# A change to a kernel

A Trainium2 kernel in raw Bass. Each change is traced through the code before it is run; then its result is given, and at the end why.

## The kernel

This version passes the check below. Parts that the changes do not touch are left out, as marked.

~~~python
from contextlib import ExitStack
import concourse.bass as bass
from concourse import mybir
ALU = mybir.AluOpType
ACT = mybir.ActivationFunctionType
F32 = mybir.dt.float32
BF16 = mybir.dt.bfloat16
F16 = mybir.dt.float16
U32 = mybir.dt.uint32
I32 = mybir.dt.int32
AX = mybir.AxisListType
P = 128
BIG = 1e30
EPS = 1e-5
def flamingo_block(nc, x_d, ctx_d, gx_d, gf_d, gate_d, exp_d, out_d):
    B, T, C = x_d.shape
    S = ctx_d.shape[1]
    E = gate_d.shape[0]
    CH = C // P
    NT = B * T // P
    GT = 4
    NG = NT // GT
    GW = GT * P
    GB = NG // B
    ORDER = [b * GB + g for g in (0, GB - 1, 1, GB - 2) for b in range(B)]
    SM = P
    SR = S - SM
    H = S // 2
    assert S == 2 * H and GB == 4
    UNITS = [(b, g // 2, g) for g in (0, 3, 1, 2) for b in range(B)]
    UNITS += [(b, h, g) for h, g in ((0, 2), (1, 1)) for b in range(B)]
    UNITS += [(b, h, g) for h, g in ((0, 3), (1, 0)) for b in range(B)]
    NU = len(UNITS)
    NB = 32
    W = T // NB
# ... lines 36 to 38 left out
    NS = H + NB - 1
    PAD = NB
    HP = 80
    GP = 96
    HG = GP + E
# ... lines 44 to 55 left out
    TB = NT // B
    KT = K * TB
    JT = KT + E - 1
    assert B == 2 and T >= P
    NX = GT
    UX = 4
    UY = 8
    UP = 2
    AHEAD = 11
    SEQ = [(0, j) for j in range(AHEAD)]
# ... lines 66 to 70 left out
    IDS, PARTS = 1, 3
    SETS = IDS + PARTS + 1
    LAST = E + 1
    G = E + 1
    x2_d = [nc.dram_tensor(f"x2_rows{b}", (T, C), F32, kind="Internal").ap() for b in range(B)]
    dist_d = nc.dram_tensor("dist_rows", (ROWS, T), F32, kind="Internal").ap()
    stop_d = nc.dram_tensor("stops", (P, NS), F32, kind="Internal").ap()
    with ExitStack() as ctx:
        def sb(name, shape, dt=F32):
            return ctx.enter_context(nc.sbuf_tensor(name, shape, dt))
        def sem(name):
            return ctx.enter_context(nc.semaphore(name))
        psum = ctx.enter_context(nc.psum_tensor("psum", [P, 8, 512], F32))
        x = sb("tokens", [P, NT, C])
        big = sb("big", [P, CH, B * T])
# ... lines 86 to 92 stand in the diff
        half = NT * C // 2
        lows, highs = flat[:, 0:half].bitcast(BF16), flat[:, half:2 * half].bitcast(BF16)
        mflat = lows[:, 0:NS * TW]
# ... lines 96 to 120 left out
        turnm, turnr = early[:, 0:HP], early[:, HP:2 * HP]
# ... lines 122 to 125 left out
        (cls, size, per, base, leave, inner, edge, outer, blk, sign, offs, offj, starts, inlane, jv, jcol) = (
            lv[:, k:k + 1] for k in range(16))
        last = sb("last_rows", [P, NB])
        flips = sb("flips", [P, P // 2])
        aab = sb("aab", [P, B])
# ... lines 131 to 136 left out
        gmean = sb("gate_means", [P, 1])[64:64 + E, :]
        stops = flat[:, half + (2 * NS + 1) * TW // 2:half + (2 * NS + 1) * TW // 2 + NS]
        xg = prow[GP:HG, :].bitcast(F32)
        gw = prow[64:64 + E, :].bitcast(F32)[:, 0:C]
# ... lines 141 to 148 left out
        ident = sb("ident", [P, P])
        ones = sb("ones", [1, P])
        am = sb("am", [P, B, C])
        ar = sb("ar", [P, B, C])
        SA = H + HG
        aTf = sb("aT", [P, max(B * CH * SA, C + JT * KT // 2 + K * TB * E)])
        aT = aTf[:, 0:B * CH * SA].rearrange("p (b c n) -> p b c n", b=B, c=CH)
        junk = aTf[:, 0:C]
        aam = sb("aam", [P, B])
        aar = sb("aar", [SR, B])
        auxs = sb("aux", [P, NT])
        sm = sb("sm", [P, B, 3, C + G], BF16)
        srs = sb("srs", [SR3, B, C + G], BF16)
        eps = sb("eps", [P, 1])
        gates = sb("gates", [P, 2])
        tgates = sb("tgates", [P, 2])
        stagef = sb("stage", [P, 2 * GT * C])
        stage = stagef[:, :].rearrange("p (h k c) -> p h k c", h=2, k=GT)
        x2 = stagef[:, :].rearrange("p (n c) -> p n c", c=C)
        st6 = sb("st6", [P, NT, 6])
        mv = sb("mv", [P, NT, 2])
# ... lines 170 to 178 stand in the diff
        stopr = work[:, 0:2, :].rearrange("p k c -> p (k c)")[:, 0:2 * (P + 160)].rearrange("p (k r) -> p k r", k=2)
        dsq, dst = work[:, 0:2, :], work[:, 2:4, :]
        gwT = sb("gwT", [P, CH, G])
        sc = sb("sc", [P, 4, NT])
        ssq, sd2 = bb, auxs
        rs2 = sb("rs2", [P, NT])
        nm2 = sb("nm2", [P, NT])
        af, rf = (a[:, :, :].rearrange("p b c -> p (b c)") for a in (am, ar))
        xgs = rf[:, 0:NT * E].rearrange("p (t e) -> p t e", e=E)
        ug = rf[:, NT * E:NT * E + TB * G].rearrange("p (t e) -> p t e", e=G)
        logit, seen = (
            rf[:, NT * E + TB * G + k * TB * E:NT * E + TB * G + (k + 1) * TB * E]
            .rearrange("p (t e) -> p t e", e=E) for k in range(2))
        order = rf[:, NT * E + TB * G + 2 * TB * E:NT * E + TB * G + 3 * TB * E].rearrange("p (e t) -> p e t", e=E)
        tops = rf[:, NT * E + TB * G + 3 * TB * E:NT * E + TB * G + 3 * TB * E + 3 * TB].rearrange(
# ... lines 194 to 214 left out
        sl = NT * E + TB * G + 3 * TB * E + 3 * TB
# ... lines 216 to 227 left out
        scale = sb("tile_shares", [P, B, JT])
        earlier = sb("earlier", [P, P], BF16)
        onesq = sb("onesq", [P, P], BF16)
# ... lines 231 to 243 left out
        def sets_of(b):
            at = 24 if b == 0 else 8
# ... lines 246 to 248 left out
        s_x = [sem(f"x_in{g}") for g in range(NG)]
        s_ctx = sem("ctx_in")
        s_ctr = sem("ctx_rest_in")
        s_gates = sem("gates_in")
        s_pad = sem("pads_out")
        s_const = sem("consts")
        s_pc = sem("pool_chain")
        s_vc = sem("dve_chain")
        s_ac = sem("act_chain")
        s_zero = sem("rest_rows_zeroed")
        s_ctxv = sem("ctx_parts")
        s_aab = sem("ctx_norms_turned")
        s_aTz = sem("ctxT_tail_zeroed")
# ... lines 262 to 264 left out
        s_aT = sem("ctxT_copied")
        s_stat = sem("stats")
        s_std = sem("std")
        s_xn = sem("xn")
        s_bb = sem("bb")
        s_tr = sem("tr")
# ... lines 271 to 276 stand in the diff
        s_do = [sem(f"dist_out{i}") for i in range(2)]
        s_dr = [sem(f"dist_chunk{i}") for i in range(DR)]
# ... lines 279 to 295 left out
        s_gin = sem("gate_in")
        s_late = sem("late_consts")
        s_gc = sem("gate_centred")
        s_gt2 = sem("gate_turned")
        s_gwc = sem("gateT_copied")
# ... lines 301 to 304 left out
        s_xgr = sem("x_gate_rows")
# ... lines 306 to 349 left out
        s_out = [sem(f"tokens_stored{g}") for g in range(NG)]
        block = ctx.enter_context(nc.Block())
        x_v = x_d.rearrange("b (g k p) c -> (b g) p k c", k=GT, p=P)
        out_v = out_d.rearrange("b (g k p) c -> (b g) p k c", k=GT, p=P)
# ... lines 354 to 356 left out
        def skewed(b, h, s0, n):
            row = seg(b, h) - (NB - 1) + s0
            at = dist_d[row:row + n, (NB - 1) * W:NB * W]
            return bass.AP(at.tensor, at.offset, [[T - W, NB], [T, n], [1, W]])
        def tile_of(t):
            return x[:, bass.ds(t, 1), :].rearrange("p o c -> p (o c)")
        def column_of(a, t, j):
# ... lines 364 to 370 stand in the diff
        AR = len(RING)
        SQUARED = [[], [], [16, 17], [18, 19], [20, 21], [22, 23], [24, 25], [26, 27, 28], [29, 30, 31]]
# ... lines 373 to 379 left out
        def _(sp):
            for g in ORDER:
                sp.dma_start(x[:, GT * g:GT * g + GT, :], x_v[g]).then_inc(s_x[g], 16)
            sp.wait_ge(s_const, CONSTS)
            for k in range(2 * B + 1):
                sp.dma_start(dist_d[k * SEG:k * SEG + PAD, :], bigtile[:, :]).then_inc(s_pad, 16)
            def distances_out(u):
                b, h, g = UNITS[u]
                at = (GB - 1 - g if h else g) * GW
                sp.wait_ge(s_dd, u + 1)
                sp.dma_start(dist_d[seg(b, h):seg(b, h) + HP, at:at + GW], dst[0:HP, u % 2, :]).then_inc(s_do[u % 2], 16)
# ... lines 391 to 405 left out
            sp.wait_ge(s_xn, GT * 7)
# ... lines 407 to 422 left out
            for h in range(2):
                for b in range(B):
                    q = (2 * h + b) * NB
                    at = stop_d[q:q + 1, 0 if h else NB - 1:NS]
# ... lines 427 to 445 left out
        def _(pool):
            nc.gpsimd.memset(ar[0:SR3, :, :], 0.0).then_inc(s_zero, 1)
            nc.gpsimd.memset(ident[:, :], 0.0).then_inc(s_pc, 1)
            for a in (turnm, turnr, flips, last):
                nc.gpsimd.memset(a[:, :], 0.0).then_inc(s_pc, 1)
            nc.gpsimd.memset(ones[:, :], 1.0).then_inc(s_const, 1)
            nc.gpsimd.memset(zeros[:, :], 0.0).then_inc(s_const, 1)
            nc.gpsimd.memset(onesq[:, :], 1.0).then_inc(s_pc, 1)
            nc.gpsimd.iota(lanei[:, 0:1], [[0, 1]], base=0, channel_multiplier=1).then_inc(s_const, 1)
            nc.gpsimd.iota(counting[:, :], [[1, W + 1]], base=1, channel_multiplier=0,
                           allow_small_or_imprecise_dtypes=True).then_inc(s_const, 1)
            nc.gpsimd.iota(thirds[:, :], [[-3, THIRDS]], base=0, channel_multiplier=1,
                           allow_small_or_imprecise_dtypes=True).then_inc(s_const, 1)
            nc.gpsimd.iota(lane[:, :], [[0, 1]], base=0, channel_multiplier=1,
                           allow_small_or_imprecise_dtypes=True).then_inc(s_const, 1)
            nc.gpsimd.iota(stripe[:, :], [[1, P]], base=0, channel_multiplier=0,
                           allow_small_or_imprecise_dtypes=True).then_inc(s_const, 1)
            nc.gpsimd.iota(full[:, :], [[P, TB]], base=0, channel_multiplier=0,
                           allow_small_or_imprecise_dtypes=True).then_inc(s_const, 1)
            nc.gpsimd.iota(tiles[:, :], [[1, JT]], base=0, channel_multiplier=0,
                           allow_small_or_imprecise_dtypes=True).then_inc(s_const, 1)
            pool.wait_ge(s_pc, 6)
            nc.gpsimd.affine_select(out=turnm[:, :], in_=turnm[:, :], compare_op=ALU.not_equal, fill=1.0,
                                    base=1 - S, pattern=[[1, HP]], channel_multiplier=1).then_inc(s_const, 1)
            nc.gpsimd.affine_select(out=turnr[:, :], in_=turnr[:, :], compare_op=ALU.not_equal, fill=1.0,
                                    base=1 - SR, pattern=[[1, HP]], channel_multiplier=1).then_inc(s_const, 1)
            for b in range(B):
                cols = flips[:, b * NB:(b + 1) * NB]
                nc.gpsimd.affine_select(out=cols, in_=cols, compare_op=ALU.not_equal, fill=1.0,
                                        base=1 - P // 2 - (b + 1) * NB, pattern=[[1, NB]],
                                        channel_multiplier=1).then_inc(s_const, 1)
            for q in range(2 * B):
                if q:
                    pool.wait_ge(s_pc, 6 + q)
                nc.gpsimd.affine_select(out=last[:, :], in_=last[:, :], compare_op=ALU.not_equal, fill=1.0,
                                        base=1 - (q + 1) * NB, pattern=[[1, NB]], channel_multiplier=1).then_inc(
                    s_pc if q < 2 * B - 1 else s_const, 1)
            nc.gpsimd.affine_select(out=earlier[:, :], in_=onesq[:, :], compare_op=ALU.is_gt, fill=0.0, base=0,
# ... lines 484 to 489 stand in the diff
                           allow_small_or_imprecise_dtypes=True).then_inc(s_late, 1)
            nc.gpsimd.iota(down[:, :], [[-1, E]], base=E, channel_multiplier=0,
                           allow_small_or_imprecise_dtypes=True).then_inc(s_late, 1)
            nc.gpsimd.memset(gwT[:, :, E], 1.0 / C).then_inc(s_late, 1)
            def weights(e):
                if e >= 2:
                    pool.wait_ge(s_wt, CH * (e - 1))
                pool.dma_start(stage[:, e % 2, :, :], exp_v[e]).then_inc(s_w[e % 2], 16)
            pool.wait_ge(s_tr, CH * NG)
            weights(0)
            weights(1)
            pool.wait_ge(s_xn, NT)
            pool.wait_ge(s_ctx, 16)
            pool.wait_ge(s_ctr, 48)
            pool.wait_ge(s_ac, 2 * B)
            pool.wait_ge(s_aT, 2 * B)
            n = 0
            for k in range(3):
                nc.gpsimd.tensor_copy(sm[:, :, k, 0:C], am[:, :, :]).then_inc(s_ctxv, 1)
                n += 1
                pool.wait_ge(s_ctxv, n)
                for p0, p1 in (((0, SR3),), ((32, 64), (64, SR3)), ((64, SR3),))[k]:
                    nc.gpsimd.tensor_copy(srs[p0:p1, :, 0:C], ar[p0:p1, :, :]).then_inc(s_ctxv, 1)
                    n += 1
                    pool.wait_ge(s_ctxv, n)
                if k < 2:
                    p0 = (0, 64)[k]
                    nc.gpsimd.tensor_tensor(am[:, :, :], am[:, :, :], sm[:, :, k, 0:C], ALU.subtract).then_inc(s_ctxv, 1)
                    pool.wait_ge(s_ctxv, n + 1)
                    nc.gpsimd.tensor_tensor(ar[p0:SR3, :, :], ar[p0:SR3, :, :], srs[p0:SR3, :, 0:C],
                                            ALU.subtract).then_inc(s_ctxv, 1)
# ... lines 521 to 592 left out
            def tokens_out(g):
                pool.wait_ge(s_x1, GT * (g + 1))
                pool.dma_start(out_v[g], x[:, GT * g:GT * g + GT, :]).then_inc(s_out[g], 16)
# ... lines 596 to 611 left out
        def _(v):
            chain = [0]
            def link(ins):
# ... lines 615 to 622 stand in the diff
            link(v.memset(edge, BIG))
            for q in range(2 * B):
                link(v.memset(edge[q * NB:q * NB + NB - 1, :], 0.0))
# ... lines 626 to 634 left out
            link(v.memset(offj[P // 2:P, :], float(T - 1)))
            v.memset(side[:, :], 0.0)
            for q in range(2 * B):
                v.memset(inner[q * NB:q * NB + 1, :], 0.0)
                link(v.memset(outer[q * NB:q * NB + 1, :], BIG))
# ... lines 640 to 645 stand in the diff
            link(v.tensor_reduce(cls, third[:, :], AX.X, ALU.add))
            link(v.scalar_tensor_tensor(cls, cls, -3.0, thirds[:, 0:1], ALU.mult, ALU.add))
# ... lines 648 to 653 left out
            link(v.tensor_scalar(base, size, CODE, None, ALU.mult))
            link(v.reciprocal(per, size))
            link(v.tensor_scalar(lanei[:, 1:2], lanei[:, 0:1], NB - 1, None, ALU.bitwise_and))
            link(v.tensor_copy(blk, lanei[:, 1:2]))
            link(v.tensor_scalar(blk, blk, -float(W), float(W * (NB - 1)), ALU.mult, ALU.add))
# ... lines 659 to 661 left out
            link(v.tensor_scalar(codes[:, 1:W1 + 1], counting[:, :], CODE, size, ALU.add, ALU.mult))
            link(v.tensor_scalar(col2[:, :], counting[:, 0:W], blk, 2.0, ALU.add, ALU.mult))
# ... lines 664 to 702 stand in the diff
            link(v.tensor_scalar(dedge, dedge, edge, None, ALU.add))
            for s in range(NS):
# ... lines 705 to 715 left out
                if s - RR >= H - 1:
                    v.wait_ge(s_mk, s - RR - (H - 1) + 1)
# ... lines 718 to 728 left out
            def fill(i):
# ... lines 730 to 802 left out
            v.tensor_tensor(xgs[:, :, :], psum[:, 2, 0:NT * E].rearrange("p (t e) -> p t e", e=E),
                            spread(std[:, 0:1], [[1, NT], [0, E]]), ALU.mult).then_inc(s_xgs, 1)
# ... lines 805 to 810 left out
            for k in range(2):
                ins = v.tensor_copy(stopr[:, k, 160:160 + SR3].rearrange("p (j r) -> p j r", j=3)[:, :, 0:SR],
                                    spread(stopr[:, k, SM:SM + 1], [[0, 3], [1, SR]]))
            ins.then_inc(s_sr, 1)
# ... lines 815 to 820 left out
            link(v.tensor_scalar(limits[:, 1, :, :, :], limits[:, 0, :, :, :], float(HT), None, ALU.subtract))
            def cells(b, half):
                n = 2 * (2 * b + half)
                cols = slice(half * HT, (half + 1) * HT)
# ... lines 825 to 828 left out
                    v.tensor_scalar(held[:, k, :], ticks[:, :], low[:, k, b:b + 1], high[:, k, b:b + 1],
                                    ALU.max, ALU.min).then_inc(s_held, 1)
# ... lines 831 to 836 stand in the diff
            def lnk(ins):
                ln[0] += 1
                ins.then_inc(s_gt, 1)
                v.wait_ge(s_gt, ln[0])
            def add_context(t):
                if t % GT == 0:
                    v.wait_ge(s_x[t // GT], 32)
                v.wait_ge(s_e, t + 1)
                v.scalar_tensor_tensor(x[:, t, :], psum[:, bank(t), :], tgates[:, 0:1], x[:, t, :],
                                       ALU.mult, ALU.add).then_inc(s_x1, 1)
            def scales(b):
                ts = slice(b * TB, (b + 1) * TB)
                v.wait_ge(s_sd2, b + 1)
                lnk(v.reciprocal(rs2[:, ts], sd2[:, ts]))
                v.tensor_tensor(sc[:, 0, ts], sc[:, 0, ts], rs2[:, ts], ALU.mult).then_inc(s_dif, 1)
            def choose(b):
                ts = slice(b * TB, (b + 1) * TB)
# ... lines 854 to 859 left out
                v.scalar_tensor_tensor(nm2[:, ts], ug[:, :, E], -1.0, mv[:, ts, 0], ALU.mult,
                                       ALU.subtract).then_inc(s_m2, 1)
# ... lines 862 to 939 left out
            def lay_shares(b):
                ts = slice(b * TB, (b + 1) * TB)
# ... lines 942 to 956 left out
                for m in range(PARTS):
                    ins = v.tensor_tensor(sets[:, IDS + m, :, :], sets[:, SETS - 1, :, :],
# ... lines 959 to 1007 left out
        def _(act):
            act.dma_start(gw[:, :], gate_d).then_inc(s_gin, 16)
            act.dma_start(am[:, :, :], ctx_d[:, 0:SM, :].rearrange("b p c -> p b c")).then_inc(s_ctx, 16)
            act.wait_ge(s_zero, 1)
            for k in range(3):
                act.dma_start(ar[32 * k:32 * k + SR, :, :],
# ... lines 1014 to 1034 stand in the diff
                if i == 0:
# ... lines 1036 to 1075 stand in the diff
                                     bias=(aab if h else aam)[0:HP, b:b + 1]).then_inc(s_dq, 1)
                act.wait_ge(s_dq, u + 1)
                if u >= 2:
# ... lines 1079 to 1095 stand in the diff
                act.wait_ge(s_cgw, 1)
                got = psum[0:G, 3, 0:B * S]
                nc.scalar.mul(cgT[:, :, 0:SM], got.rearrange("p (b r) -> p b r", b=B)[:, :, 0:SM],
                              tgates[0:G, 0:1]).then_inc(s_cgc, 1)
                for b in range(B):
                    rest = psum[0:G, 3, b * S + SM:b * S + SM + 1]
                    nc.scalar.mul(cgT[:, b, SM:SM + SR3].rearrange("p (k r) -> p k r", k=3)[:, :, 0:SR],
                                  bass.AP(rest.tensor, rest.offset, [rest.ap[0], [0, 3], [1, SR]]),
                                  tgates[0:G, 0:1]).then_inc(s_cgc, 1)
            def ctx_gate_rows():
                act.wait_ge(s_cg, 2)
                for to, n, at in ((cgx, P, 320), (cgr, SR3, 352)):
                    nc.scalar.mul(to[:, :, :].rearrange("p b e -> p (b e)"), psum[0:n, 3, at:at + B * G],
                                  -0.5).then_inc(s_cgc, 1)
            def expert_in(n):
                act.wait_ge(s_wt, n + 1)
                nc.scalar.copy(expT[:, n // CH, n % CH, :], psum[:, n % 2, :]).then_inc(s_wc, 1)
            def table(c):
                s0, s1 = c * CS, min((c + 1) * CS, NS)
                act.wait_ge(s_tabp, c + 1)
                nc.scalar.activation(itab[:, s0:s1, 2:W + 2],
                                     psum[:, 5 + c % 2, 0:(s1 - s0) * W].rearrange("p (s w) -> p s w", w=W),
                                     ACT.Relu, scale=size).then_inc(s_tabc, 1)
            def keep_last(s):
                m = s - (H - 1)
                act.wait_ge(s_row, s + 1)
                if m >= MR:
                    act.wait_ge(s_mm, 2 * (m - MR + 1))
                nc.scalar.mul(mrow[:, m % MR, :], rring[:, s % RR, 1:W1], last[:, m:m + 1]).then_inc(s_mk, 1)
            act.wait_ge(s_xn, NT)
# ... lines 1126 to 1131 stand in the diff
                table(c)
                if c == CG_AT:
                    ctx_gate()
                if c == CG_AT + 1:
                    ctx_gate_rows()
                if c < E:
                    for n in range(CH):
                        expert_in(CH * c + n)
            def lane_numbers():
# ... lines 1141 to 1146 stand in the diff
                    act.wait_ge(s_sq, t)
                if t % TB == 0:
                    act.wait_ge(s_m2, t // TB + 1)
                nc.scalar.activation(junk, x[:, t, :], ACT.Square, bias=nm2[:, t:t + 1],
                                     accum_out=ssq[:, t:t + 1]).then_inc(s_sq, 1)
            def root(b):
                ts = slice(b * TB, (b + 1) * TB)
                act.wait_ge(s_sq, (b + 1) * TB)
                nc.scalar.activation(sd2[:, ts], ssq[:, ts], ACT.Sqrt, scale=1.0 / C,
                                     bias=eps[:, 0:1]).then_inc(s_sd2, 1)
            def centred(t):
# ... lines 1158 to 1161 left out
                nc.scalar.activation(x2[:, t % NX, :], x[:, t, :], ACT.Identity, bias=nm2[:, t:t + 1]).then_inc(s_xn2, 1)
            def shares(b):
                act.wait_ge(s_dif, b + 1)
                ts = slice(b * TB, (b + 1) * TB)
                nc.scalar.activation(sc[:, 1, ts], sc[:, 0, ts], ACT.Exp).then_inc(s_gte, 1)
# ... lines 1167 to 1178 left out
            def copy_in(n):
# ... lines 1180 to 1182 left out
                nc.scalar.copy(xinT[:, n % UX, :, :].rearrange("p c n -> p (c n)"), psum[:, n % UP, :]).then_inc(s_yc, 1)
            def copy_out(n):
# ... lines 1185 to 1188 left out
                if n >= UY:
                    was, i = SEQ[n - UY]
                    act.wait_ge(s_add[was], 16 * (i + 1))
                nc.scalar.mul(yout(n), psum[:, UP + n % UP, :], scale[:, b, j:j + 1]).then_inc(s_ye, 1)
# ... lines 1193 to 1207 left out
                    shares(1)
        @block.tensor
# ... lines 1210 to 1216 stand in the diff
                a, cnt = (am, SM) if r == 0 else (ar, SR)
# ... lines 1218 to 1238 stand in the diff
                    if i:
                        pe.wait_ge(s_tra, CH * (i - 1) + c + 1)
                    for k in range(GT):
# ... lines 1242 to 1277 stand in the diff
                e, c = n // CH, n % CH
                if c == 0:
# ... lines 1280 to 1282 left out
                for k in range(GT):
                    ins = nc.tensor.transpose(psum[:, n % 2, k * P:(k + 1) * P],
                                              stage[:, e % 2, k, c * P:(c + 1) * P], ident[:, :])
                ins.then_inc(s_wt, 1)
            def table(c):
# ... lines 1288 to 1292 left out
                to = psum[:, 5 + c % 2, 0:n * W].rearrange("p (s w) -> p s w", w=W)
                one = columns[:, :]
                nc.tensor.matmul(to, eye[:, 0, :], bass.AP(one.tensor, one.offset, [one.ap[0], [0, n], [1, W]]),
                                 start=True, stop=False)
                nc.tensor.matmul(to, eye[:, 1, :], ups[:, c % GR, 0:n, :], start=False, stop=False)
                nc.tensor.matmul(to, eye[:, 2, :], mtab[:, s0:s1, 2:W + 2], start=False, stop=True).then_inc(s_tabp, 1)
# ... lines 1299 to 1305 left out
            def ctx_gate():
                pe.wait_ge(s_late, 4)
                pe.wait_ge(s_gwc, B + 1)
                pe.wait_ge(s_dq, NU)
                for b in range(B):
                    for h in range(2):
                        for c in range(CH):
                            rows = aT[:, b, c, 0:H] if h == 0 else aT[:, b, c, H:S][:, ::-1]
                            ins = nc.tensor.matmul(psum[0:G, 3, b * S + h * H:b * S + (h + 1) * H], gwT[:, c, :], rows,
                                                   start=(c == 0), stop=(c == CH - 1))
                ins.then_inc(s_cg, 1)
            def ctx_gate_turn():
                pe.wait_ge(s_cgc, 3)
                for b in range(B):
                    nc.tensor.transpose(psum[:, 3, 320 + b * G:320 + (b + 1) * G], cgT[:, b, 0:SM], ident[0:G, 0:G])
                    ins = nc.tensor.transpose(psum[0:SR3, 3, 352 + b * G:352 + (b + 1) * G], cgT[:, b, SM:SM + SR3],
                                              ident[0:G, 0:G])
                ins.then_inc(s_cg, 1)
            def x_gate(t):
                ins = nc.tensor.transpose(psum[:, 2, t * E:(t + 1) * E], xg[:, t * P:(t + 1) * P],
# ... lines 1326 to 1472 left out
_OUTS = [((2, 2048, 512), 'float32')]
# ... lines 1474 to 1489 left out
    got = tuple(r.results[0][f"out_{i}_dram"] for i in range(len(_OUTS)))
    return got[0]
~~~

## The check

Each version is built for the chip and then run in the instruction-level simulator with its race detector on. The run must end, and the outputs must be finite and agree with the reference within bounds. A version can fail by a data race, a semaphore race, a deadlock, NaN or inf, wrong values, a read of memory that it has not written, or a refusal by the build. The simulator fills memory that was never written with NaN and refuses most reads of bytes that still belong to an earlier tile. The race detector takes semaphore waits and drains, with what follows from them, as order. Queue order serves between TensorE's matmuls and transposes, except in the row-tile case below; on another engine it does not order a compute instruction's write after an earlier compute instruction's read, whatever the distance. It also counts as data races, when nothing orders them, two engines on one PSUM bank and 32-partition quadrant, reads included; two matmuls from different row tiles of one tiling mode into one bank and quadrant; and two Pool instructions in which different Q7 cores both read or both write the same 16 partitions, the cores being counted from each operand's start partition. A wait on an engine's compute instruction covers its earlier compute instructions. Most reads of SBUF or PSUM bytes last written under another tensor's name are refused, padding included.

## Change 1, to the kernel above

~~~diff
--- before.py
+++ after.py
@@ -86,7 +86,9 @@
         xT = big
         expT = big[:, :, :].rearrange("p c n -> p (c n)").rearrange("p (e c d) -> p e c d", e=E, c=CH)
         prow = sb("prow", [P, 2 * B * T], BF16)
-        bbrow = prow[0:3, 0:B * T]
+        BK = 3 * B * GT
+        bbT = prow[0:BK, 0:NG // 2 * P].rearrange("p (j n) -> p j n", n=P)
+        pick = prow[0:BK, NG // 2 * P:NG // 2 * P + B * GT * HP].rearrange("p (k m) -> p k m", m=HP)
         pmain = prow[:, 0:B * T].rearrange("p (b t) -> p b t", b=B)
         prest = prow[:, B * T:2 * B * T].rearrange("p (b t) -> p b t", b=B)
         flat = x[:, :, :].rearrange("p t c -> p (t c)")
@@ -170,9 +172,8 @@
         std = sb("std", [P, NT])
         rstd = sb("rstd", [P, NT])
         bb = sb("bb", [P, NT])
-        bb3 = sb("bb_pieces", [P, NT, 3])
-        bbp = sb("bb_piece", [P, 3, GT], BF16)
-        one3 = sb("one3", [3, HG], BF16)
+        bb3 = sb("bb_pieces", [P, NG // 2, BK])
+        bbp = sb("bb_piece", [P, 3, B, GT], BF16)
         work = sb("work", [P, 4, GW])
         tmpq = work[:, 2, 0:3 * NS].rearrange("p (k s) -> p k s", k=3)
         held = work[:, 2:4, :].rearrange("p k c -> p (k c)").bitcast(F16).rearrange("p (k c) -> p k c", k=2)
@@ -271,6 +272,7 @@
         s_tra = sem("tr_copied")
         s_bbp = sem("bb_rows")
         s_bbr = sem("bb_rows_copied")
+        s_pick = sem("bb_pick_set")
         s_d2 = sem("d2")
         s_dq = sem("dq")
         s_dd = sem("dd")
@@ -364,7 +366,7 @@
             return a[:, bass.ds(t, 1), j:j + 1].rearrange("p o c -> p (o c)")
         left = [min(q + 1, NB - 1) for q in range(NB)]
         right = [max(q - 1, 0) for q in range(NB)]
-        CONSTS = 19
+        CONSTS = 17
         TR = (0, 1, 5, 6)
         CG_AT = 0
         RING = (4, 5, 0, 1, 2, 3)
@@ -484,6 +486,13 @@
                                     pattern=[[1, P]], channel_multiplier=-1).then_inc(s_const, 1)
             nc.gpsimd.affine_select(out=ident[:, :], in_=ident[:, :], compare_op=ALU.not_equal, fill=1.0, base=0,
                                     pattern=[[-1, P]], channel_multiplier=1).then_inc(s_const, 1)
+            one = onesq[0:BK, 0:1]
+            nc.gpsimd.affine_select(out=pick, in_=bass.AP(one.tensor, one.offset, [one.ap[0], [0, B * GT], [0, HP]]),
+                                    compare_op=ALU.is_ge, fill=0.0, base=0, pattern=[[-3, B * GT], [0, HP]],
+                                    channel_multiplier=1).then_inc(s_pick, 1)
+            pool.wait_ge(s_pick, 1)
+            nc.gpsimd.affine_select(out=pick, in_=pick, compare_op=ALU.is_ge, fill=0.0, base=2,
+                                    pattern=[[3, B * GT], [0, HP]], channel_multiplier=-1).then_inc(s_pick, 1)
             nc.gpsimd.iota(ticks[:, :], [[1, HT]], base=0, channel_multiplier=0,
                            allow_small_or_imprecise_dtypes=True).then_inc(s_late, 1)
             nc.gpsimd.iota(numbers[:, :, :], [[0, K], [P, TB]], base=0, channel_multiplier=1,
@@ -615,8 +624,6 @@
                 chain[0] += 1
                 ins.then_inc(s_vc, 1)
                 v.wait_ge(s_vc, chain[0])
-            v.memset(one3[:, 0:HP], 1.0).then_inc(s_const, 1)
-            v.memset(one3[:, HP:HG], 0.0).then_inc(s_const, 1)
             v.memset(eps[:, :], EPS).then_inc(s_eps, 1)
             v.memset(bigtile[:, :], BIG).then_inc(s_const, 1)
             v.memset(aT[:, :, :, S:SA], 0.0).then_inc(s_aTz, 1)
@@ -640,6 +647,44 @@
             for q in range(2 * B):
                 b = q % B
                 v.memset(side[q * NB:(q + 1) * NB, b:b + 1], 1.0)
+            def stats(i, ks):
+                g = ORDER[i]
+                v.wait_ge(s_x[g], 16)
+                for k in ks:
+                    ins = v.bn_stats(st6[:, GT * g + k, :], x[:, GT * g + k, :])
+                if ks[-1] == GT - 1:
+                    link(ins)
+                    for k in range(GT):
+                        v.bn_aggr(mv[:, GT * g + k, :], st6[:, GT * g + k, :]).then_inc(s_stat, 1)
+            def norm(i):
+                g = ORDER[i]
+                sl = slice(GT * g, GT * g + GT)
+                v.wait_ge(s_std, i + 1)
+                link(v.reciprocal(rstd[:, sl], std[:, sl]))
+                if i >= 2:
+                    v.wait_ge(s_tr, CH * (i - 1))
+                for k in range(GT):
+                    t = GT * g + k
+                    v.tensor_scalar(stage[:, i % 2, k, :], x[:, t, :], mv[:, t, 0:1], rstd[:, t:t + 1],
+                                    ALU.subtract, ALU.mult).then_inc(s_xn, 1)
+            def by_batch(a):
+                return a.rearrange("p (b t) -> p b t", b=B)
+            def squared_norms(j):
+                ts = slice(GT * ORDER[2 * j], GT * ORDER[2 * j] + GT)
+                var = mv[:, :, :].rearrange("p (b t) k -> p b t k", b=B)[:, :, ts, 1]
+                rs, aux, bbs = by_batch(rstd[:, :])[:, :, ts], by_batch(auxs[:, :])[:, :, ts], by_batch(bb[:, :])[:, :, ts]
+                link(v.tensor_tensor(aux, var, rs, ALU.mult))
+                link(v.scalar_tensor_tensor(bbs, aux, float(C), rs, ALU.mult, ALU.mult))
+                for k in range(3):
+                    link(v.tensor_copy(bbp[:, k, :, :], bbs))
+                    if k < 2:
+                        link(v.tensor_tensor(bbs, bbs, bbp[:, k, :, :], ALU.subtract))
+                v.tensor_copy(bb3[:, j, :].rearrange("p (b t k) -> p k b t", k=3, b=B), bbp[:, :, :, :]).then_inc(s_bb, 1)
+            for i in range(NG):
+                stats(i, range(GT))
+                norm(i)
+                if i % 2:
+                    squared_norms(i // 2)
             v.wait_ge(s_const, CONSTS)
             v.tensor_copy(columns[:, :], counting[:, 1:W1])
             link(v.tensor_scalar(third[:, :], thirds[:, :], 0.0, None, ALU.is_ge))
@@ -664,39 +709,6 @@
             for k, f in enumerate((1.0, -0.5, -4.0 * W)):
                 ins = v.tensor_scalar(eye[:, k, :], ident[:, :], f, None, ALU.mult)
             ins.then_inc(s_lane, 1)
-            def stats(i, ks):
-                g = ORDER[i]
-                v.wait_ge(s_x[g], 16)
-                for k in ks:
-                    ins = v.bn_stats(st6[:, GT * g + k, :], x[:, GT * g + k, :])
-                if ks[-1] == GT - 1:
-                    link(ins)
-                    for k in range(GT):
-                        v.bn_aggr(mv[:, GT * g + k, :], st6[:, GT * g + k, :]).then_inc(s_stat, 1)
-            def norm(i):
-                g = ORDER[i]
-                sl = slice(GT * g, GT * g + GT)
-                v.wait_ge(s_std, i + 1)
-                link(v.reciprocal(rstd[:, sl], std[:, sl]))
-                if i >= 2:
-                    v.wait_ge(s_tr, CH * (i - 1))
-                for k in range(GT):
-                    t = GT * g + k
-                    v.tensor_scalar(stage[:, i % 2, k, :], x[:, t, :], mv[:, t, 0:1], rstd[:, t:t + 1],
-                                    ALU.subtract, ALU.mult).then_inc(s_xn, 1)
-                link(v.tensor_tensor(auxs[:, sl], mv[:, sl, 1], rstd[:, sl], ALU.mult))
-                link(v.scalar_tensor_tensor(bb[:, sl], auxs[:, sl], float(C), rstd[:, sl], ALU.mult, ALU.mult))
-                for k in range(3):
-                    link(v.tensor_copy(bbp[:, k, :], bb[:, sl]))
-                    if k < 2:
-                        link(v.tensor_tensor(bb[:, sl], bb[:, sl], bbp[:, k, :], ALU.subtract))
-                v.tensor_copy(bb3[:, sl, :].rearrange("p t k -> p k t"), bbp[:, :, :]).then_inc(s_bb, 1)
-            stats(0, range(GT))
-            norm(0)
-            for i in range(NG):
-                if i + 1 < NG:
-                    stats(i + 1, range(GT))
-                    norm(i + 1)
             dedge = flat[:, dlo:dlo + DR * CS * W1].rearrange("p (n w) -> p n w", w=W1)[:, :, 0]
             v.wait_ge(s_xn, NT)
             link(v.memset(dedge, 0.0))
@@ -831,6 +843,7 @@
                 for k, rows in enumerate((pmain, prest)):
                     v.wait_ge(s_held, n + k + 1)
                     v.tensor_tensor(rows[:, b, cols], held[:, k, :], ticks[:, :], ALU.is_equal).then_inc(s_p, 1)
+            v.wait_ge(s_ac, 2 * B + 1)
             cells(0, 0)
             cells(0, 1)
             ln = [0]
@@ -1014,21 +1027,6 @@
                               ctx_d[:, SM:S, :].rearrange("b p c -> p b c")).then_inc(s_ctr, 16)
             act.dma_start(gates[:, 0:1], bass.AP(gx_d.tensor, gx_d.offset, [[0, P], [1, 1]])).then_inc(s_gates, 16)
             act.dma_start(gates[:, 1:2], bass.AP(gf_d.tensor, gf_d.offset, [[0, P], [1, 1]])).then_inc(s_gates, 16)
-            act.wait_ge(s_ctx, 16)
-            for a, aa, n in ((am, aam, SM), (ar, aar, SR)):
-                if n == SR:
-                    act.wait_ge(s_gin, 16)
-                    nc.scalar.activation(dst[64:64 + E, 1, :], gw[:, :], ACT.Copy, scale=-1.0 / C,
-                                         accum_out=gmean[:, :]).then_inc(s_gc, 1)
-                    act.wait_ge(s_gc, 1)
-                    nc.scalar.activation(gw[:, :], gw[:, :], ACT.Identity, bias=gmean[:, 0:1]).then_inc(s_gc, 1)
-                    act.wait_ge(s_ctr, 48)
-                for b in range(B):
-                    nc.scalar.activation(dst[0:n, 0, :], a[0:n, b, :], ACT.Square,
-                                         accum_out=aa[0:n, b:b + 1]).then_inc(s_ac, 1)
-                    act.wait_ge(s_ac, (b + 1) + (B if n == SR else 0))
-            act.wait_ge(s_gates, 32)
-            nc.scalar.activation(tgates[:, :], gates[:, :], ACT.Tanh).then_inc(s_ac, 1)
             def roots(i):
                 g = ORDER[i]
                 act.wait_ge(s_stat, GT * (i + 1))
@@ -1036,40 +1034,53 @@
                     act.wait_ge(s_eps, 1)
                 nc.scalar.activation(std[:, GT * g:GT * g + GT], mv[:, GT * g:GT * g + GT, 1], ACT.Sqrt,
                                      bias=eps[:, 0:1]).then_inc(s_std, 1)
-            roots(0)
-            for n in range(2 * B):
+            def context_turned(n):
                 b, r = n % B, n // B
                 act.wait_ge(s_aTp, n + 1)
                 lo, cnt = (0, SM) if r == 0 else (SM, SR)
-                got = psum[:, n % 2, 0:CH * cnt].rearrange("p (c i) -> p c i", c=CH)
+                got = psum[:, 2 + n % 2, 0:CH * cnt].rearrange("p (c i) -> p c i", c=CH)
                 if r == 0:
                     nc.scalar.mul(aT[:, b, :, 0:H], got[:, :, 0:H], -2.0)
                 nc.scalar.mul(aT[:, b, :, S + H - lo - cnt:S + H - max(lo, H)][:, :, ::-1],
                               got[:, :, max(lo, H) - lo:cnt], -2.0).then_inc(s_aT, 1)
-            act.wait_ge(s_aab, 1)
-            nc.scalar.copy(aab[0:HP, :], psum[0:HP, 4, 0:B]).then_inc(s_aab, 1)
-            act.wait_ge(s_gt2, 1)
-            act.wait_ge(s_aTz, 1)
-            for b in range(B):
-                nc.scalar.copy(aT[:, b, :, H + GP:H + HG],
-                               psum[:, 7, 0:CH * E].rearrange("p (c e) -> p c e", c=CH)).then_inc(s_gwc, 1)
-            nc.scalar.copy(gwT[:, :, 0:E], psum[:, 7, 0:CH * E].rearrange("p (c e) -> p c e", c=CH)).then_inc(s_gwc, 1)
+            def context_norms():
+                for a, aa, n in ((am, aam, SM), (ar, aar, SR)):
+                    if n == SM:
+                        act.wait_ge(s_ctx, 16)
+                    else:
+                        act.wait_ge(s_ctr, 48)
+                    for b in range(B):
+                        nc.scalar.activation(dst[0:n, 0, :], a[0:n, b, :], ACT.Square,
+                                             accum_out=aa[0:n, b:b + 1]).then_inc(s_ac, 1)
+                        act.wait_ge(s_ac, (b + 1) + (B if n == SR else 0))
+            def context_norms_turned():
+                act.wait_ge(s_aab, 1)
+                nc.scalar.copy(aab[0:HP, :], psum[0:HP, 7, 0:B]).then_inc(s_aab, 1)
+            def gate_centred():
+                act.wait_ge(s_gin, 16)
+                nc.scalar.activation(dst[64:64 + E, 1, :], gw[:, :], ACT.Copy, scale=-1.0 / C,
+                                     accum_out=gmean[:, :]).then_inc(s_gc, 1)
+                act.wait_ge(s_gc, 1)
+                nc.scalar.activation(gw[:, :], gw[:, :], ACT.Identity, bias=gmean[:, 0:1]).then_inc(s_gc, 1)
+            def gate_turned():
+                act.wait_ge(s_gt2, 1)
+                act.wait_ge(s_aTz, 1)
+                got = psum[:, 7, 64:64 + CH * E].rearrange("p (c e) -> p c e", c=CH)
+                for b in range(B):
+                    nc.scalar.copy(aT[:, b, :, H + GP:H + HG], got).then_inc(s_gwc, 1)
+                nc.scalar.copy(gwT[:, :, 0:E], got).then_inc(s_gwc, 1)
             def copy(i, c):
                 g = ORDER[i]
                 act.wait_ge(s_tr, CH * i + c + 1)
                 nc.scalar.copy(xT[:, c, g * GW:(g + 1) * GW], psum[:, TR[c], :]).then_inc(s_tra, 1)
-            def bb_row(i):
-                g = ORDER[i]
-                act.wait_ge(s_bbp, i + 1)
-                nc.scalar.copy(bbrow[:, g * GW:(g + 1) * GW], psum[0:3, 4, :]).then_inc(s_bbr, 1)
+            def bb_row(j):
+                act.wait_ge(s_bbp, j + 1)
+                nc.scalar.copy(bbT[:, j, :], psum[0:BK, 4, 0:P]).then_inc(s_bbr, 1)
             def distances(u):
                 b, h, g = UNITS[u]
                 act.wait_ge(s_d2, u + 1)
-                if u == 0:
+                if h:
                     act.wait_ge(s_aab, 2)
-                if h:
-                    at = (b * GB + g) * GW
-                    nc.scalar.copy(xg[:, at:at + GW], psum[GP:HG, 2 + u % 2, :]).then_inc(s_xgr, 1)
                 if u >= 2:
                     act.wait_ge(s_dd, u - 1)
                 nc.scalar.activation(dsq[0:HP, u % 2, :], psum[0:HP, 2 + u % 2, :], ACT.Relu,
@@ -1079,17 +1090,32 @@
                     act.wait_ge(s_do[u % 2], 16 * (u // 2))
                 to = dst[0:HP, u % 2, :]
                 nc.scalar.activation(to[:, ::-1] if h else to, dsq[0:HP, u % 2, :], ACT.Sqrt).then_inc(s_dd, 1)
-            for i in range(NG + 1):
-                if i >= 1:
-                    bb_row(i - 1)
-                if i < NG:
-                    for c in range(CH):
-                        copy(i, c)
-                    if i + 1 < NG:
-                        roots(i + 1)
+                if h:
+                    at = (b * GB + g) * GW
+                    nc.scalar.copy(xg[:, at:at + GW], psum[GP:HG, 2 + u % 2, :]).then_inc(s_xgr, 1)
+            roots(0)
+            for n in range(B):
+                context_turned(n)
+            for i in range(NG):
+                for c in range(CH):
+                    copy(i, c)
+                if i == 0:
+                    for n in range(B, 2 * B):
+                        context_turned(n)
+                if i + 1 < NG:
+                    roots(i + 1)
+                if i == 0:
+                    context_norms()
+                    gate_centred()
+                if i % 2:
+                    bb_row(i // 2)
                 if i >= 1:
                     distances(i - 1)
-            for u in range(NG, NU):
+                if i == 1:
+                    context_norms_turned()
+                if i == 2:
+                    gate_turned()
+            for u in range(NG - 1, NU):
                 distances(u)
             def ctx_gate():
                 act.wait_ge(s_cg, 1)
@@ -1126,6 +1152,9 @@
             act.wait_ge(s_lane, 1)
             nc.scalar.copy(words[:, :, 0:W1 + 1], bass.AP(codes[:, :].tensor, codes[:, :].offset,
                                                           [codes[:, :].ap[0], [0, NS + 1], [1, W1 + 1]])).then_inc(s_code, 1)
+            act.wait_ge(s_gates, 32)
+            nc.scalar.activation(tgates[:, :], gates[:, :], ACT.Tanh).then_inc(s_ac, 1)
+            act.wait_ge(s_ac, 2 * B + 1)
             for c in range(NC):
                 for s in range(max(H - 1, c * CS), min(NS, (c + 1) * CS)):
                     keep_last(s)
@@ -1141,6 +1170,7 @@
                 nc.scalar.copy(lanes[:, :, :], bass.AP(stripe[:, :].tensor, stripe[:, :].offset,
                                                        [stripe[:, :].ap[0], [1, P], [0, KT]])).then_inc(s_lfill, 1)
             lane_numbers()
+            nc.scalar.activation(gates[:, 0:1], eps[:, :], ACT.Sqrt)
             def squares(t):
                 act.wait_ge(s_x1, t + 1)
                 if t:
@@ -1210,7 +1240,7 @@
         def _(pe):
             pe.wait_ge(s_const, CONSTS)
             pe.wait_ge(s_ctx, 16)
-            for n in range(2 * B):
+            def context(n):
                 b, r = n % B, n // B
                 if n == B:
                     pe.wait_ge(s_ctr, 48)
@@ -1218,21 +1248,20 @@
                 if n >= 2:
                     pe.wait_ge(s_aT, n - 1)
                 for c in range(CH):
-                    ins = nc.tensor.transpose(psum[:, n % 2, c * cnt:(c + 1) * cnt], a[0:cnt, b, c * P:(c + 1) * P],
+                    ins = nc.tensor.transpose(psum[:, 2 + n % 2, c * cnt:(c + 1) * cnt], a[0:cnt, b, c * P:(c + 1) * P],
                                               ident[0:cnt, 0:cnt])
                 ins.then_inc(s_aTp, 1)
-                if n == B - 1:
-                    pe.wait_ge(s_gc, 2)
-                    for k in range(CH):
-                        ins = nc.tensor.transpose(psum[:, 7, k * E:(k + 1) * E], gw[:, k * P:(k + 1) * P],
-                                                  ident[64:64 + E, 64:64 + E])
-                    ins.then_inc(s_gt2, 1)
-            pe.wait_ge(s_aT, 2 * B)
-            pe.wait_ge(s_ac, 2 * B)
-            pe.wait_ge(s_aTz, 1)
-            nc.tensor.matmul(psum[0:HP, 4, 0:B], turnm[:, :], aam[:, :], start=True, stop=False)
-            nc.tensor.matmul(psum[0:HP, 4, 0:B], turnr[0:SR, :], aar[:, :], start=False, stop=True).then_inc(s_aab, 1)
-            pe.wait_ge(s_aab, 2)
+            def context_norms():
+                pe.wait_ge(s_ac, 2 * B)
+                nc.tensor.matmul(psum[0:HP, 7, 0:B], turnm[:, :], aam[:, :], start=True, stop=False)
+                nc.tensor.matmul(psum[0:HP, 7, 0:B], turnr[0:SR, :], aar[:, :], start=False, stop=True).then_inc(s_aab, 1)
+            def gate():
+                pe.wait_ge(s_gc, 2)
+                pe.wait_ge(s_aab, 2)
+                for k in range(CH):
+                    ins = nc.tensor.transpose(psum[:, 7, 64 + k * E:64 + (k + 1) * E], gw[:, k * P:(k + 1) * P],
+                                              ident[64:64 + E, 64:64 + E])
+                ins.then_inc(s_gt2, 1)
             def transposes(i):
                 pe.wait_ge(s_xn, GT * (i + 1))
                 for c in range(CH):
@@ -1242,36 +1271,55 @@
                         ins = nc.tensor.transpose(psum[:, TR[c], k * P:(k + 1) * P],
                                                   stage[:, i % 2, k, c * P:(c + 1) * P], ident[:, :])
                     ins.then_inc(s_tr, 1)
-            def bb_turn(i):
-                g = ORDER[i]
-                pe.wait_ge(s_bb, i + 1)
-                if i:
-                    pe.wait_ge(s_bbr, i)
-                for k in range(GT):
-                    ins = nc.tensor.transpose(psum[0:3, 4, k * P:(k + 1) * P], bb3[:, GT * g + k, :], ident[:, :])
-                ins.then_inc(s_bbp, 1)
-            def products(u):
+            def bb_turn(j):
+                pe.wait_ge(s_bb, j + 1)
+                if j:
+                    pe.wait_ge(s_bbr, j)
+                nc.tensor.transpose(psum[0:BK, 4, 0:P], bb3[:, j, :], ident[:, :]).then_inc(s_bbp, 1)
+            def products(u, turn=None):
                 b, h, g = UNITS[u]
+                j = ORDER.index(b * GB + g) // 2
                 at = (b * GB + g) * GW
                 if u >= 2:
                     pe.wait_ge(s_dq, u - 1)
+                    was = sum(h for _, h, _ in UNITS[:u - 1])
+                    if was:
+                        pe.wait_ge(s_xgr, was)
                 m = HG if h else HP
                 if h:
                     pe.wait_ge(s_gwc, B)
+                to = psum[:, 2 + u % 2, :]
                 for c in range(CH):
-                    nc.tensor.matmul(psum[0:m, 2 + u % 2, :], aT[:, b, c, h * H:h * H + m],
-                                     xT[:, c, at:at + GW], start=(c == 0), stop=False)
-                nc.tensor.matmul(psum[0:m, 2 + u % 2, :], one3[:, 0:m], bbrow[:, at:at + GW],
-                                 start=False, stop=True).then_inc(s_d2, 1)
-            for i in range(NG + 1):
-                if i >= 1:
-                    bb_turn(i - 1)
+                    ins = nc.tensor.matmul(to[0:m, :], aT[:, b, c, h * H:h * H + m], xT[:, c, at:at + GW],
+                                           start=(c == 0), stop=(c == CH - 1))
+                    if c == 0 and turn is not None:
+                        bb_turn(turn)
+                    if c == CH - 2:
+                        if turn is not None or u == 0:
+                            pe.wait_ge(s_bbr, j + 1)
+                        if u == 0:
+                            pe.wait_ge(s_pick, 2)
+                        for k in range(GT):
+                            nc.tensor.matmul(to[0:HP, k * P:(k + 1) * P], pick[:, b * GT + k, :], bbT[:, j, :],
+                                             start=False, stop=False)
+                ins.then_inc(s_d2, 1)
+            for n in range(B):
+                context(n)
+            transposes(0)
+            for n in range(B, 2 * B):
+                context(n)
+            pe.wait_ge(s_aT, 2 * B)
+            pe.wait_ge(s_aTz, 1)
+            for i in range(1, NG + 1):
                 if i < NG:
                     transposes(i)
-                if i >= 1:
-                    pe.wait_ge(s_tra, CH * i)
-                    pe.wait_ge(s_bbr, i)
-                    products(i - 1)
+                else:
+                    pe.wait_ge(s_tra, CH * NG)
+                products(i - 1, i // 2 if i % 2 else None)
+                if i == 1:
+                    context_norms()
+                if i == 2:
+                    gate()
             for u in range(NG, NU):
                 products(u)
             def expert_turn(n):
~~~

### Trace

1. The hunks, in order.
 - `bbrow` becomes `bbT` and `pick`, views of `prow[0:BK]`, BK = 3*2*4 = 24.
 - `bb3` becomes [P, NG//2, BK], `bbp` gains a batch axis, `one3` goes.
 - New semaphore `s_pick`; `CONSTS` goes from 19 to 17.
 - Pool builds `pick` with two affine_selects.
 - Vector: `one3` memsets go; stats/norm move ahead of the constants; `squared_norms` runs per pair of groups; a wait on `s_ac` precedes `cells`.
 - Scalar: context norms, gate centring, Tanh and copies become functions in a new order; banks move (context turn to 2/3, norms and gate to 7); a Sqrt into `gates` is added.
 - Tensor: the same order changes; the squared norms enter through `pick` matmuls.

2. Shapes. B=2, T=2048, C=512, so NT=32, NG=8, GB=4, CH=4, GW=512. `prow` has 8192 bf16 columns. `bbT` takes 4*128 = 512 columns; `pick` takes 8*80 = 640, columns 512 to 1151. ORDER = [0,4,3,7,1,5,2,6], so each pair shares g: pair j=1 is groups 3 and 7. `xg = prow[GP:HG]` is partitions 96 and up, `gw` 64 and up; partitions 0 to 23 are disjoint from both. SBUF growth: `bb3` goes from 384 to 384 bytes, `bbp` from 24 to 48, `one3` falls away. No space question.

3. CONSTS. Removed increments: two `one3` memsets, 19-2 = 17. The new selects increment `s_pick`. The count agrees. Vector's `bigtile` memset still precedes the stats, so SP and PE get theirs.

4. `pick`. Element (p,k,m) of the first select: p-3k >= 0, else 0. Second: 2+3k-p >= 0. So 1 for 3k <= p <= 3k+2. The source is `onesq[0:24,0:1]` with zero steps. `onesq` is written by Pool's memset, and `pool.wait_ge(s_pc, 6)` covers it. The pattern [[-3,8],[0,80]] matches the 3-D view. The in-place second select waits on `s_pick`. The same-partition Pool rule concerns different cores; all operands start at partition 0.

5. Layout of `bb3[:, j, :]`: "p (b t k) -> p k b t", index 12b+3t+k. Matmul uses `pick[:, b*GT+k, :]`, selecting rows 3(4b+k) to +2: batch b, tile k, all three pieces. `bbT[:, j, :]` is [24,128]. Output is `to[0:80, k*128:...]`, 80 by 128. Values agree: sum of three bf16 pieces times 1. Does `h` differ? Formerly rows HP to HG got zeros, now they are simply not written. For h=1 the group of c=0 writes 0:HG with start, so `has_written` is set for the quadrants; the pick matmuls accumulate. HP=80 spans three quadrants, the third (64 to 95) holding rows 80 to 95, which keep their data. Rows 96 and up belong to the fourth quadrant and are untouched.

6. `squared_norms(j)`: ts = slice(GT*ORDER[2j], +4), ORDER[2j] = 0,3,1,2, within 0 to 15. `by_batch` gives tiles ts and 16+ts, matching groups g and g+4. `var` integer-indexes `mv` to [P,2,4]. `rstd` needs the link in `norm(i)`, given. `mv` by bn_aggr: ordered through `s_stat` and `s_std` waits. `bbp` of j+1 against the last tensor_copy's read at j: that copy increments `s_bb` and is not linked. Between come stats and norm of two groups, with `link(ins)` waits on `s_vc` for later Vector instructions, and a wait on an instruction covers its earlier ones. Closed. `bb3` slices differ per j.

7. The `stage` reuse: `norm(i)` waits `s_tr >= CH*(i-1)`. Vector order: stats(0), norm(0), stats(1), norm(1), squared_norms(0), stats(2), norm(2) needing s_tr 4. PE must finish transposes(0) first. PE order: context(0), context(1), transposes(0), context(2), context(3), then transposes(1), products(0, turn 0). transposes(0) needs `s_xn` 4 and constants. norm needs `s_std` from Scalar `roots(0)`, its first compute. roots(0) waits `s_stat` 4 and `s_eps`. No cycle.

8. Scalar loop against PE. i=0: context_turned 0,1; copy(0,c); context_turned(2,3); roots(1); context_norms; gate_centred. i=1: copy(1,c) needs `s_tr` 8, PE's transposes(1), which waits `s_tra` for each c (1 to 4, done), `s_xn` 8, needing roots(1). PE waits `s_aT >= 2B` = 4 first; given at i=0. roots(2); bb_row(0) needs `s_bbp` 1, from bb_turn(0) inside products(0). products(0) waits no `s_tra` of its own, but transposes(1) waited s_tra up to CH*0+4 = 4. bb_turn waits `s_bb` 1. Then PE waits `s_bbr` 1, given by bb_row(0). distances(0) waits `s_d2` 1. Then Scalar context_norms_turned waits `s_aab` 1: PE context_norms after products(0), needing `s_ac` 4. Given. i=2: copy(2), roots(3), distances(1): products(1) with turn None, i=2, i//2 unused. gate after products(1): `s_gc` 2, `s_aab` 2 given. gate_turned waits `s_gt2`, `s_aTz`. products(2) at i=3 turns 1. Scalar i=3: copy(3), roots(4), bb_row(1), distances(2). bb_turn(1) needs s_bb 2, from squared_norms(1), after norm(3). Norm(3) needs roots(3). Good. Last: PE i=8 waits `s_tra` 32, products(7, None); before it i=7 turned 3. j for u: UNITS[0..7] order is g 0,3,1,2 by b; ORDER.index//2 = u//2, so for u=i-1, i odd, j=(i-1)/2 = i//2. Agrees.

9. Does bb_turn inside an open group harm it? bb_turn writes bank 4, products banks 2/3; start flags are per bank. Bank 4 has K 128. The `pick` matmuls have K=24, a row tile of 32 rows at row 0, while the main ones have K=128. Into one bank and quadrant come matmuls of different tile sizes, both starting at row tile 0. The check names different row tiles of one tiling mode; all pick matmuls sit on row tile 0. The previous K=3 `one3` matmul had the same position. Within a pick set the four outputs use disjoint columns of one row tile.

10. Banks 2/3 first use: contexts 0 to 3 use 2,3,2,3; products(0) writes bank 2 after `s_aT >= 4`. `s_aT` increments only on the second Scalar instruction for r=0; that completion covers the earlier. context n=2 waits `s_aT >= 1`, n=3 waits 2. Bank 7: context_norms writes columns 0:B; Scalar reads it; gate waits `s_aab` 2 before writing bank 7. Good. TR banks 0,1,5,6 and 4 stay clear.

11. `s_dq` and `xg`: distances now issues the xg copy last. products(u) waits `s_dq >= u-1`, plus `s_xgr >= was`, was = number of h units in UNITS[:u-1], up to u-2, the bank's previous user. At u=10: UNITS[:9] has one h unit (u=8); right. ctx_gate later uses bank 3 after `s_dq >= NU`=16; unit 15's bank is 3 (2+15%2), and its xg copy from bank 3 is now issued after the `s_dq` increment and both later Scalar steps. Is ctx_gate's write to bank 3 ordered after that read? ctx_gate waits `s_late` 4, `s_gwc` 3, `s_dq` 16. None covers the last xg copy. x_gate likewise writes bank 2, last read by unit 14's copy. Does anything earlier on PE order it? table(0) precedes: CG_AT = 0, and the Scalar side calls table(c) then ctx_gate. PE table waits stand in omitted lines; its `ups`/`mtab` inputs come from Vector's cost recurrence, which depends on the stored distances, through `s_dd` and SP loads. The `s_dd` increment precedes the xg copy on Scalar, so it does not cover it either. But `keep_last` and the words copy follow on Scalar: the recurrence needs `s_mk`, incremented by Scalar after the xg copies, from row H - 1 + RR on, and a wait on an engine's compute instruction covers its earlier ones. `mrow` is produced by keep_last after all distances. So if PE's ctx_gate follows its `mrow` matmuls, order holds; the position of that call is left out. Scalar's side matches PE placing it near the table calls.

12. Vector and the recurrence: `dst` reuse by `context_norms` (work rows 2 slot 0) and `gate_centred` (`dst[64:66,1,:]`) all on Scalar. Question: is distances(0)'s write to `dst[:,0,:]` ordered after the Square writes? context_norms waits its own `s_ac`; yes. gate_centred's write of slot 1 is followed by `act.wait_ge(s_gc, 1)`. Closed. The first `dsq` activation uses `aam` bias, waited. For h=0, `aab` is not needed.

13. `tmpq`, `held` are views of `work`; Vector use is later than `s_xn` as before. The stats now precede the constants from `columns` to `eye`. `third`, `codes`, `eye` may alias `flat`, i.e. x? `eye` and `codes` declarations are left out, and they move later, which is the safer direction.

14. aT's tail: rows H+80 to H+95 zeroed by Vector `s_aTz`; PE waits it before products. Rows GP to HG written by gate_turned; h=1 waits `s_gwc >= B`. h=0 products use 0:80 of H=S/2, which touch columns beyond? S = 128+SR, and H is at most HP, so column range 0:80 reads the second half's data, all written. SA = H+HG covers h=1. gate_turned's write of aT columns H+96 on is not read by h=0 units.

15. Tanh now runs late, after `s_gates` 32, then `s_ac` 5. Vector's new `v.wait_ge(s_ac, 2*B+1)` precedes `cells` and so add_context's `tgates[:, 0:1]`. ctx_gate's `tgates` read on Scalar follows the wait on 5. Pool's `s_ac` wait of 4 covers the four Squares reading am and ar; Tanh is fifth. The second half of tgates is presumably read later on Scalar or Vector. The dummy `activation(gates[:, 0:1], eps, Sqrt)` overwrites `gates` after Tanh read it and was waited on; nothing else reads it in print. `eps` is written and waited.

16. `prow` reuse: `pmain` written by `cells` over `bbT`/`pick` bytes: Vector write after PE's reads, which end with products(15). The chain through `s_d2`, Scalar and `s_ac` 5 (Scalar waited all `s_d2`; the pick matmuls precede the incrementing last one) covers it. `xg` reads by x_gate precede, likely through `s_xgs`.

17. Forecast. The riskiest access is the last xg copies out of banks 2 and 3 after `s_dq` 16; what orders PE's ctx_gate behind them was not found in print. No certain fault follows, so a pass is the likelier end, with a bank race as the main alternative.

Verdict before the run: it passes the check (chance of passing: 69 in 100).

### Result

The version passed the check. It also gave the right result on a Trainium2 chip.

## Why change 1 passed

A near version deadlocked:

~~~text
DeadlockException: Deadlock detected!
simulate(): machine quiescent with 24 timeline(s) still parked — deadlock:
  core 0 I-1278: parked on SemWait { wait: SyncWait { sync_type: semaphore, id: 125, ant_name: Some("std"), wait_mode: sem_ge_imm, wait_value: Some(4), wait_reg: None }, receive_overhead_ns: 7 }
  core 0 I-3215: parked on SemWait { wait: SyncWait { sync_type: semaphore, id: 118, ant_name: Some("ctx_norms_turned"), wait_mode: sem_ge_imm, wait_value: Some(2), wait_reg: None }, receive_overhead_ns: 8 }
[cut]
~~~

From that version to this one:

~~~diff
--- before.py
+++ after.py
@@ -1080,5 +1080,5 @@
                 b, h, g = UNITS[u]
                 act.wait_ge(s_d2, u + 1)
-                if u == 0:
+                if h:
                     act.wait_ge(s_aab, 2)
                 if u >= 2:
~~~

The easiest place to break is Scalar's own program order. `context_norms_turned()` makes the second `s_aab` increment. It is called at `i == 1`, after `distances(i - 1)`, that is `distances(0)`.

The bias is `(aab if h else aam)`, so only an h unit reads `aab`, and the passing version waits under `if h:`. By `UNITS`, units 0 and 1 have h = 0. The first h unit is 2, reached by `distances(2)` at i = 3, when `s_aab` already stands at 2.

The near version has `if u == 0:` before the same wait. Scalar then waits inside `distances(0)` for an increment that only its own later copy gives.

The message fits. Scalar has issued `roots(0)` to `roots(2)`, so `s_std` stops at 3 and Vector's `norm(3)` parks on `std` 4. The wait on `ctx_norms_turned` 2 may be Scalar's in `distances(0)` or PE's in `gate()`: by the code both park there, and the message names no engine.

The call order decides it: an in-order queue cannot wait for its own later instruction. In the old kernel the `aab` copy stood before every `distances` call, so `u == 0` was safe there. The near version on a chip: not run.

The trace in hindsight. The forecast was right. Step 8, which walks Scalar against PE, and step 12, "For h=0, `aab` is not needed", decide it, though neither locates the first h unit.

Step 11's count is false: "UNITS[:9] has one h unit (u=8)". The h units there are 2, 3, 6 and 7, so `was` is 4, and unit 8 has h = 0. Step 1 errs in two details: Tanh stays an inline call, and the gate was in bank 7 before, so only its columns move, to 64 on. Step 14's zeroed "H+80 to H+95" is a guess: the memset covers `S:SA`, and S is not printed.

Step 11 leaves the order for the last `xg` copies to the left-out place of PE's `ctx_gate` call; for that write none is needed: it takes `psum[0:G, 3]` and unit 15's copy reads `psum[GP:HG, 3]`, different quadrants of the bank. Step 12's "`dst[64:66,1,:]`" guesses E, which is not printed. Step 15's "presumably" rests on left-out lines, and step 16's "through `s_xgs`" names the wrong semaphore: before `cells` Vector waits on `s_xg`.

To carry over. When a producer is moved later on the same in-order engine as a wait for it, find the first trip that truly reads the value, and check that the wait stands there and the producer is issued before it.
